# A change to a kernel

A Trainium2 kernel in Tile for eight cores. Each change is traced through the code before it is run; then its result is given, and at the end why.

## The inputs

From the reference program:

~~~python
kernel_name = 'mk_conv_seq_d2_conv_nchw384_70bf76'
~~~

The reference program's inputs, by name, type and shape, before any split over the cores:

~~~text
x: bfloat16 [8, 384, 32, 32]
L0_conv_w_qkv: bfloat16 [1152, 384]
L0_conv_b_qkv: bfloat16 [1152]
L0_conv_w_proj: bfloat16 [384, 384]
L0_conv_b_proj: bfloat16 [384]
L0_conv_g1: bfloat16 [384]
L0_conv_beta1: bfloat16 [384]
L0_conv_g2: bfloat16 [384]
L0_conv_beta2: bfloat16 [384]
L0_conv_w_fc1: bfloat16 [1536, 384]
L0_conv_b_fc1: bfloat16 [1536]
L0_conv_w_fc2: bfloat16 [384, 1536]
L0_conv_b_fc2: bfloat16 [384]
L1_conv_dw_w: bfloat16 [384, 1, 7, 7]
L1_conv_dw_b: bfloat16 [384]
L1_conv_ln_w: bfloat16 [384]
L1_conv_ln_b: bfloat16 [384]
L1_conv_w1: bfloat16 [384, 1536]
L1_conv_b1: bfloat16 [1536]
L1_conv_grn_gamma: bfloat16 [1536]
L1_conv_grn_beta: bfloat16 [1536]
L1_conv_w2: bfloat16 [1536, 384]
L1_conv_b2: bfloat16 [384]
~~~

## The kernel

This version passes the check below.

~~~python
from collections import deque
import concourse.bass as bass
from concourse import mybir
from concourse.libnrt import PhysicalAddress, get_dma_mask_from_physical, logical_to_physical_core_id
from concourse.masks import make_identity
BF = mybir.dt.bfloat16
F32 = mybir.dt.float32
I32 = mybir.dt.int32
ACT = mybir.ActivationFunctionType
OP = mybir.AluOpType
AX = mybir.AxisListType
ENG = mybir.EngineType
C = 384
HID = 1536
NT = 1024
HT = 512
SCALE = 48 ** -0.5
SAFE = 1e25
PW = 38
PR = 40
CHUNKS = ((0, 13), (13, 23), (23, 32))
def input_shard_spec():
    return {"x": (("core_a", "core_b", "hbm"), None, None, None)}
class Filler:
    def __init__(self):
        self.q = deque()
        self.budget = 0.0
        self.last = -100
    def add(self, cost, fn, dl, gap=0):
        self.q.append((cost, fn, dl, gap))
    def _pop(self, now):
        cost, fn, _, _ = self.q.popleft()
        fn()
        self.budget -= cost
        self.last = now
    def force(self, now):
        while any(u[2] <= now for u in self.q):
            self._pop(now)
    def pump(self, now):
        cum, need = 0.0, 0.0
        for cost, _, dl, _ in self.q:
            cum += cost
            need = max(need, cum / max(1, dl - now))
        self.budget = min(self.budget, 0.0) + need
        while self.q and self.budget > 0 and now - self.last >= self.q[0][3]:
            self._pop(now)
    def flush(self):
        while self.q:
            self._pop(0)
def kernel(tc, ins, outs):
    nc = tc.nc
    out = outs[0]
    V, S, G, T, SY = nc.vector, nc.scalar, nc.gpsimd, nc.tensor, nc.sync
    with tc.sbuf_pool(name="const", bufs=1) as cp, tc.sbuf_pool(name="main", bufs=1) as mp, \
            tc.tile_pool(name="dram", bufs=1, space=bass.MemoryType.DRAM) as dp:
        l0bg = tc.sbuf_pool(name="l0b", bufs=1, side="right")
        lb = l0bg.__enter__()
        l0ag = tc.sbuf_pool(name="l0a", bufs=1)
        la = l0ag.__enter__()
        pools = []
        def open_psum(name, **kw):
            g = tc.psum_pool(name=name, bufs=1, reuse_waits="tile")
            pools.append((g, g.__enter__(), kw))
        def close_psum():
            pools.pop()[0].__exit__(None, None, None)
        def mm(dt=F32):
            _, pool, kw = pools[-1]
            return pool.tile([128, 512], dt, name="mm", tag="mm", bufs=kw["mm"])
        open_psum("pa", mm=1)
        pa = pools[-1][1]
        x = mp.tile([128, 3, NT], BF, name="x")
        xin = ins["x"][0].rearrange("(t p) h w -> p t (h w)", p=128)
        stE = cp.tile([128, 128], BF, name="stE")
        V.memset(stE[:], 0.0)
        V.memset(stE[0:4, 48:49], 1.0)
        V.memset(stE[0:4, 112:113], 1.0)
        ones = cp.tile([128, 128], BF, name="ones")
        V.memset(ones[:], 1.0)
        bq = ins["L0_conv_b_qkv"]
        wqkv = la.tile([128, 3, 3 * C], BF, name="wqkv")
        wq_in = ins["L0_conv_w_qkv"]
        for q in range(2):
            SY.dma_start(out=x[:, :, q * 256:(q + 1) * 256], in_=xin[:, :, q * 256:(q + 1) * 256])
        S.dma_start(out=stE[8:11, :], in_=ins["L0_conv_g1"].rearrange("(t p) -> t p", p=128))
        S.dma_start(out=stE[11:14, :], in_=ins["L0_conv_beta1"].rearrange("(t p) -> t p", p=128))
        SY.dma_start_transpose(out=wqkv[:, :, C:2 * C], in_=wq_in[C:2 * C, :])
        SY.dma_start_transpose(out=wqkv[:, :, 0:C], in_=wq_in[0:C, :])
        for (r0, o0) in ((0, C), (4, 0)):
            G.dma_start(out=stE[r0:r0 + 4, :].rearrange("m (e s) -> m e s", s=64)[:, :, 0:48],
                        in_=bq[o0:o0 + C].rearrange("(m e d) -> m e d", e=2, d=48))
        SY.dma_start(out=x[:, :, HT:], in_=xin[:, :, HT:])
        SY.dma_start_transpose(out=wqkv[:, :, 2 * C:3 * C], in_=wq_in[2 * C:3 * C, :])
        S.preload_act_table_set("natural_log_exp_and_others")
        ident = cp.tile([128, 128], BF, name="ident")
        make_identity(nc, ident[:])
        epsc = {}
        for e in (1e-5, 1e-6):
            epsc[e] = cp.tile([128, 1], F32, name=f"eps{len(epsc)}")
            G.memset(epsc[e][:], e)
        wqk = la.tile([128, 3, 8, 2, 64], BF, name="wqk")
        for kt in range(3):
            G.memset(wqk[:, kt, :, :, 48:64], 0.0)
        vt = la.tile([128, 8, 8, 50], BF, name="vt")
        G.memset(vt[:, :, :, 48:50], 1.0)
        identf = cp.tile([128, 128], F32, name="identf")
        V.tensor_copy(out=identf[:], in_=ident[:])
        wproj = lb.tile([128, 3, C], BF, name="wproj")
        wf1 = lb.tile([128, 3, HID], BF, name="wf1")
        wf2 = lb.tile([128, 12, C], BF, name="wf2")
        w1 = cp.tile([128, 3, HID], BF, name="w1")
        w2 = cp.tile([128, 12, C], BF, name="w2")
        SY.dma_start_transpose(out=wproj[:], in_=ins["L0_conv_w_proj"][:, :])
        SY.dma_start_transpose(out=wf1[:], in_=ins["L0_conv_w_fc1"][:, :])
        SY.dma_start_transpose(out=wf2[:], in_=ins["L0_conv_w_fc2"][:, :])
        SY.dma_start(out=w1[:], in_=ins["L1_conv_w1"].rearrange("(t p) d -> p t d", p=128))
        SY.dma_start(out=w2[:], in_=ins["L1_conv_w2"].rearrange("(t p) d -> p t d", p=128))
        wsel = cp.tile([128, 12, 2, 7], BF, name="wsel")
        V.memset(wsel[:], 0.0)
        dw = ins["L1_conv_dw_w"].rearrange("(g c) o kh kw -> c g (o kh) kw", c=32)
        for s in range(4):
            for gy in range(2):
                if s + 4 * gy < 7:
                    SY.dma_start(out=wsel[32 * s:32 * s + 32, :, gy, :], in_=dw[:, :, s + 4 * gy, :])
        names = ["L0_conv_b_proj", "L0_conv_g2", "L0_conv_beta2", "L0_conv_b_fc1", "L0_conv_b_fc2", "L1_conv_dw_b",
                 "L1_conv_ln_w", "L1_conv_ln_b", "L1_conv_b1", "L1_conv_grn_gamma", "L1_conv_grn_beta", "L1_conv_b2"]
        vecin = {n: ins[n] for n in names}
        vecin["b_v"] = bq[2 * C:3 * C]
        names = ["b_v"] + names
        stA = cp.tile([128, 128], BF, name="stA")
        V.memset(stA[:], 0.0)
        col = {}
        r = 0
        for n in names:
            k = vecin[n].shape[0] // 128
            col[n] = r
            r += k
        yp = cp.tile([128, 3, PR, PW], BF, name="yp")
        def late_loads():
            for n in names:
                k = vecin[n].shape[0] // 128
                G.dma_start(out=stA[col[n]:col[n] + k, :], in_=vecin[n].rearrange("(t p) -> t p", p=128))
            G.memset(yp[:], 0.0)
        vecE = cp.tile([128, 32], F32, name="vecE")
        vecs = cp.tile([128, 128], F32, name="vecs")
        def vc(n, i):
            return vecs[:, col[n] + i: col[n] + i + 1]
        mask = cp.tile([128, 32], BF, name="mask")
        wc = cp.tile([128, 12, 14, 32], BF, name="wc")
        gbeta = cp.tile([128, 12], BF, name="gbeta")
        b2p = cp.tile([128, 3], F32, name="b2p")
        def late_vecs():
            tpA = mm(BF)
            T.transpose(tpA[:, 0:128], stA[:], ident[:])
            V.tensor_copy(out=vecs[:], in_=tpA[:, 0:128])
            V.tensor_copy(out=gbeta[:], in_=vecs[:, col["L1_conv_grn_beta"]:col["L1_conv_grn_beta"] + 12])
            G.tensor_tensor(out=mask[:], in0=ident[:, 0:32], in1=ident[:, 32:64], op=OP.add)
            G.tensor_tensor(out=mask[:], in0=mask[:], in1=ident[:, 64:96], op=OP.add)
            G.tensor_tensor(out=mask[:], in0=mask[:], in1=ident[:, 96:128], op=OP.add)
            for g in range(12):
                G.tensor_tensor(out=wc[:, g], in0=mask[:].unsqueeze(1).broadcast_to([128, 14, 32]),
                                in1=wsel[:, g].rearrange("p a b -> p (a b)").unsqueeze(2).broadcast_to([128, 14, 32]),
                                op=OP.mult)
        def emit_b2():
            ps = mm()
            for co in range(3):
                for k in range(12):
                    T.matmul(ps[:, co:co + 1], lhsT=w2[:, k, co * 128:(co + 1) * 128], rhs=gbeta[:, k:k + 1],
                             start=k == 0, stop=k == 11)
            V.tensor_tensor(out=b2p[:], in0=ps[:, 0:3], in1=vecs[:, col["L1_conv_b2"]:col["L1_conv_b2"] + 3], op=OP.add)
        def layernorm(n, src, dst, gcol, bcol, eps, alloc, act_help=False, split=False):
            st = {}
            def sums():
                st["ps"] = ps = alloc()
                for ct in range(3):
                    T.matmul(ps[:, 0:n], lhsT=ones[:], rhs=src(ct), start=ct == 0, stop=ct == 2)
                if not split:
                    cen()
            def cen():
                ps = st["ps"]
                st["xc"] = xc = mp.tile([128, 3, HT], BF, name="xc", tag="ln_xc", bufs=2)
                sq = mp.tile([128, 3, HT], BF, name="sq", tag="ln_sq", bufs=2)
                st["sq"] = sq
                for ct in range(3):
                    V.scalar_tensor_tensor(out=xc[:, ct, 0:n], in0=ps[:, 0:n], scalar=-1.0 / C, in1=src(ct), op0=OP.mult,
                                           op1=OP.add)
                    if act_help:
                        S.activation(out=sq[:, ct, 0:n], in_=xc[:, ct, 0:n], func=ACT.Square)
                    else:
                        V.tensor_tensor(out=sq[:, ct, 0:n], in0=xc[:, ct, 0:n], in1=xc[:, ct, 0:n], op=OP.mult)
            def sqs():
                st["ps2"] = ps2 = alloc()
                for ct in range(3):
                    T.matmul(ps2[:, 0:n], lhsT=ones[:], rhs=st["sq"][:, ct, 0:n], start=ct == 0, stop=ct == 2)
            def fin():
                xc, ps2 = st["xc"], st["ps2"]
                lnv = mp.tile([128, HT], F32, name="lnv", tag="ln_v", bufs=2)
                rs = mp.tile([128, HT], BF, name="rs", tag="ln_r", bufs=2)
                S.activation(out=lnv[:, 0:n], in_=ps2[:, 0:n], func=ACT.Ln, bias=epsc[eps][:], scale=1.0 / C)
                S.activation(out=rs[:, 0:n], in_=lnv[:, 0:n], func=ACT.Exp, scale=-0.5)
                for ct in range(3):
                    V.tensor_tensor(out=xc[:, ct, 0:n], in0=xc[:, ct, 0:n], in1=rs[:, 0:n], op=OP.mult)
                    if act_help and ct == 1:
                        S.activation(out=dst(ct), in_=xc[:, ct, 0:n], func=ACT.Identity, scale=gcol(ct), bias=bcol(ct))
                    else:
                        V.tensor_scalar(out=dst(ct), in0=xc[:, ct, 0:n], scalar1=gcol(ct), scalar2=bcol(ct), op0=OP.mult,
                                        op1=OP.add)
            return (sums, cen, sqs, fin) if split else (sums, sqs, fin)
        xn = mp.tile([128, 3, NT], BF, name="xn")
        qk = la.tile([128, 8, NT], BF, name="qk")
        h = lb.tile([128, 12, HT], BF, name="h")
        ot = lb.tile([128, 3, NT], BF, name="ot")
        otok = la.tile([128, 4, C], BF, name="otok")
        db = mp.tile([128, 2, 2, 4, 2, 4], F32, name="db")
        sl = [slice(0, HT), slice(HT, NT)]
        ordered = tc.manual_schedule(engines={ENG.PE, ENG.Activation, ENG.Pool})
        ordered.__enter__()
        wt = mm()
        def warm(n):
            for _ in range(n):
                T.matmul(wt[:].rearrange("p (a b) -> p a b", b=128), lhsT=ones[:],
                         rhs=ones[:].unsqueeze(1).broadcast_to([128, 4, 128]), start=True, stop=True)
        def al0():
            return pa.tile([128, 2, HT], F32, name="s", tag="s", bufs=3)[:, 0]
        def alo():
            return pa.tile([128, 512], F32, name="o", tag="o", bufs=1)
        def ln1(t, n, alloc, help_, split=False):
            return layernorm(n, lambda ct: x[:, ct, t:t + n], lambda ct: xn[:, ct, t:t + n],
                             lambda ct: vecE[:, 8 + ct:9 + ct], lambda ct: vecE[:, 11 + ct:12 + ct], 1e-5, alloc, help_, split)
        def wqk_copy(m, eng):
            o0 = 96 * m
            for kt in range(3):
                eng(out=wqk[:, kt, m, :, 0:48], in_=wqkv[:, kt, o0:o0 + 96].rearrange("p (e d) -> p e d", d=48))
        la1, lb1, lc1 = ln1(0, 256, al0, True), ln1(256, 256, al0, True), ln1(HT, HT, alo, False, True)
        warm(5)
        la1[0]()
        lb1[0]()
        warm(2)
        la1[1]()
        lb1[1]()
        tpE = pa.tile([128, 2, HT], BF, name="s", tag="s", bufs=3)
        T.transpose(tpE[:, 0, 0:128], stE[:], ident[:])
        V.tensor_copy(out=vecE[:], in_=tpE[:, 0, 0:32])
        dve_order = tc.manual_schedule(engines={ENG.DVE})
        lc1[0]()
        dve_order.__enter__()
        la1[2]()
        lb1[2]()
        for m in (4, 0, 5, 1, 6, 2, 7, 3):
            wqk_copy(m, G.tensor_copy)
        late_loads()
        warm(5)
        def qk_part(m, t, n, alloc=mm):
            ps = alloc()
            for kt in range(3):
                T.matmul(ps[:, 0:n], lhsT=wqk[:, kt, m].rearrange("p e d -> p (e d)"), rhs=xn[:, kt, t:t + n], start=kt == 0,
                         stop=kt == 2)
            bcol = (m - 4) if m >= 4 else 4 + m
            V.tensor_scalar(out=qk[:, m, t:t + n], in0=ps[:, 0:n], scalar1=vecE[:, bcol:bcol + 1], scalar2=None, op0=OP.add)
        def qk_unit(m, f):
            qk_part(m, f * HT, HT)
        def v_unit(t):
            ps = mm()
            for kt in range(3):
                T.matmul(ps[:, 0:C], lhsT=xn[:, kt, t * 128:(t + 1) * 128], rhs=wqkv[:, kt, 2 * C:3 * C],
                         start=kt == 0, stop=kt == 2)
            V.tensor_copy(out=vt[:, t, :, 0:48], in_=ps[:, 0:C].rearrange("p (h d) -> p h d", h=8))
        qk_part(4, 0, 256, al0)
        warm(3)
        qk_part(4, 256, 256, al0)
        warm(2)
        qk_unit(0, 0)
        lc1[1]()
        dve_order.__exit__(None, None, None)
        def fallback(qb):
            with tc.For_i(0, 4, hint_engines=()) as p:
                kc = la.tile([128, NT], BF, name="kc", tag="kc", bufs=1)
                qc = la.tile([128, HT], BF, name="qc", tag="qc", bufs=1)
                vcur = la.tile([128, 8, 2, 50], BF, name="vcur", tag="vcur", bufs=1)
                V.tensor_copy(out=kc[:], in_=qk[:, bass.ds(p + 4, 1), :].rearrange("p o n -> p (o n)"))
                V.tensor_copy(out=qc[:], in_=qk[:, bass.ds(p, 1), sl[qb]].rearrange("p o n -> p (o n)"))
                V.tensor_copy(out=vcur[:], in_=vt[:, :, bass.ds(p * 2, 2), :])
                rm = la.tile([128, 8], F32, name="rm", tag="rm", bufs=1)
                for e in range(2):
                    hp = slice(64 * e, 64 * e + 48)
                    for t in range(4):
                        two = la.tile([128, 2], F32, name="two", tag="two", bufs=2)
                        for kh in range(2):
                            ps = mm()
                            T.matmul(ps[:], lhsT=qc[hp, t * 128:(t + 1) * 128], rhs=kc[hp, sl[kh]], start=True, stop=True)
                            V.tensor_reduce(out=two[:, kh:kh + 1], in_=ps[:], axis=AX.X, op=OP.max)
                        V.tensor_reduce(out=rm[:, e * 4 + t:e * 4 + t + 1], in_=two[:], axis=AX.X, op=OP.max, negate=True)
                ps = mm()
                T.transpose(ps[0:8, 0:128], rm[:], identf[:])
                rmT = la.tile([8, 128], BF, name="rmT", tag="rmT", bufs=1)
                V.tensor_copy(out=rmT[:], in_=ps[0:8, 0:128])
                for e in range(2):
                    SY.dma_start(out=qc[64 * e + 48:64 * e + 49, :].rearrange("o (t q) -> o t q", t=4),
                                 in_=rmT[4 * e:4 * e + 4, :])
                for e in range(2):
                    hp = slice(64 * e, 64 * e + 49)
                    Pf = la.tile([128, 8, HT], BF, name="Pf", tag="Pf", bufs=1)
                    for kt in range(8):
                        ps = mm()
                        T.matmul(ps[:], lhsT=kc[hp, kt * 128:(kt + 1) * 128], rhs=qc[hp, :], start=True, stop=True)
                        S.activation(out=Pf[:, kt], in_=ps[:], func=ACT.Exp, scale=SCALE)
                    o = mm()
                    ov = o[:].rearrange("p (q d) -> p q d", d=128)
                    for q in range(4):
                        for kt in range(8):
                            T.matmul(ov[:, q, 0:49], lhsT=Pf[:, kt, q * 128:(q + 1) * 128],
                                     rhs=vcur[:, kt, e, 0:49],
                                     start=kt == 0, stop=kt == 7)
                    rf = la.tile([128, 4, 1], F32, name="rf", tag="rf", bufs=2)
                    V.reciprocal(out=rf[:], in_=ov[:, :, 48:49])
                    V.tensor_tensor(out=otok[:, :, bass.ds(p * 96 + e * 48, 48)], in0=ov[:, :, 0:48],
                                    in1=rf[:].broadcast_to([128, 4, 48]), op=OP.mult)
        def av_groups(qb, p, P):
            o = pa.tile([128, 2, 4, 64], F32, name="o", tag="o", bufs=1)
            for e in range(2):
                for q in range(4):
                    for kt in range(8):
                        T.matmul(o[:, e, q, 0:49], lhsT=P[:, kt, e, q * 128:(q + 1) * 128],
                                 rhs=vt[:, kt, 2 * p + e, 0:49], start=kt == 0, stop=kt == 7)
                    if e == 0 or q < 3:
                        yield
            V.tensor_copy(out=db[:, qb, 0, p], in_=o[:, :, :, 48])
            V.reciprocal(out=db[:, qb, 1, p], in_=db[:, qb, 0, p])
            for e in range(2):
                V.tensor_tensor(out=otok[:, :, p * 96 + e * 48:p * 96 + e * 48 + 48], in0=o[:, e, :, 0:48],
                                in1=db[:, qb, 1, p, e].unsqueeze(2).broadcast_to([128, 4, 48]), op=OP.mult)
        def flag_max(qb):
            dm = mp.tile([128, 1], F32, name=f"dm{qb}")
            V.tensor_reduce(out=dm[:], in_=db[:, qb].rearrange("p k a e q -> p (k a e q)"), axis=AX.X, op=OP.max)
            return dm
        def flag_calc(qb, dm):
            nT = mm()
            T.transpose(nT[0:1, 0:128], dm[:], identf[:])
            nm2 = mp.tile([1, 1], F32, name=f"nm{qb}")
            V.tensor_reduce(out=nm2[:], in_=nT[0:1, 0:128], axis=AX.X, op=OP.max)
            flag = mp.tile([1, 1], I32, name=f"flag{qb}")
            V.tensor_scalar(out=flag[:], in0=nm2[:], scalar1=SAFE, scalar2=None, op0=OP.is_gt)
            return flag
        def guard(qb, flag):
            fv = nc.values_load(flag[0:1, 0:1], engines=[ENG.PE, ENG.Activation, ENG.DVE, ENG.SP, ENG.Pool], min_val=0, max_val=1,
                                skip_runtime_bounds_check_because="a comparison result")
            with tc.If(fv != 0):
                fallback(qb)
        def o_transpose(qb, ct):
            tp = mm(BF)
            for q in range(4):
                T.transpose(tp[:, q * 128:(q + 1) * 128], otok[:, q, ct * 128:(ct + 1) * 128], ident[:])
            V.tensor_scalar(out=ot[:, ct, sl[qb]], in0=tp[:], scalar1=vc("b_v", ct), scalar2=None, op0=OP.add)
        def proj(f, co):
            ps = mm()
            for kt in range(3):
                T.matmul(ps[:], lhsT=wproj[:, kt, co * 128:(co + 1) * 128], rhs=ot[:, kt, sl[f]], start=kt == 0, stop=kt == 2)
            V.scalar_tensor_tensor(out=x[:, co, sl[f]], in0=ps[:], scalar=vc("L0_conv_b_proj", co), in1=x[:, co, sl[f]],
                                   op0=OP.add, op1=OP.add)
        def fc1(f, m, alloc):
            ps = alloc()
            for kt in range(3):
                T.matmul(ps[:], lhsT=wf1[:, kt, m * 128:(m + 1) * 128], rhs=xn[:, kt, sl[f]], start=kt == 0, stop=kt == 2)
            return ps
        def fc1_pre(m, alloc=mm):
            ps = fc1(0, m, alloc)
            V.tensor_scalar(out=h[:, m], in0=ps[:], scalar1=vc("L0_conv_b_fc1", m), scalar2=None, op0=OP.add)
        def fc2(f, co):
            ps = mm()
            for k in range(12):
                T.matmul(ps[:], lhsT=wf2[:, k, co * 128:(co + 1) * 128], rhs=h[:, k], start=k == 0, stop=k == 11)
            V.scalar_tensor_tensor(out=yp[:, co, 3 + 16 * f:19 + 16 * f, 3:35],
                                   in0=ps[:].rearrange("p (r w) -> p r w", w=32), scalar=vc("L0_conv_b_fc2", co),
                                   in1=x[:, co, sl[f]].rearrange("p (r w) -> p r w", w=32), op0=OP.add, op1=OP.add)
        def ln2(f, alloc):
            return layernorm(HT, lambda ct: x[:, ct, sl[f]], lambda ct: xn[:, ct, sl[f]],
                             lambda ct: vc("L0_conv_g2", ct), lambda ct: vc("L0_conv_beta2", ct), 1e-5, alloc)
        fl = Filler()
        fl.add(0.8, lambda: qk_unit(5, 0), 3)
        fl.add(0.8, lambda: qk_unit(1, 0), 4)
        fl.add(0.8, lc1[2], 4)
        fl.add(0.0, lc1[3], 4)
        for t in range(4):
            fl.add(0.6, lambda t=t: v_unit(t), 8, 1)
        fl.add(0.8, lambda: qk_unit(4, 1), 8)
        fl.add(0.8, lambda: qk_unit(5, 1), 12)
        for t in range(4, 8):
            fl.add(0.6, lambda t=t: v_unit(t), 12)
        for p in range(2, 4):
            fl.add(0.8, lambda p=p: qk_unit(4 + p, 0), 8 * p)
            fl.add(0.8, lambda p=p: qk_unit(p, 0), 8 * p)
            fl.add(0.8, lambda p=p: qk_unit(4 + p, 1), 8 * p + 4)
        fl.add(0.3, late_vecs, 26)
        for p in range(4):
            fl.add(0.8, lambda p=p: qk_unit(p, 1), 32 + 2 * p)
        slots = [(s, kt) for k0 in (0, 4) for s in (0, 1) for kt in range(k0, k0 + 4)]
        slots += [(s, kt) for s in range(2, 8) for kt in range(8)]
        avs = {12 + i: (0, 2) for i in range(4)}
        for s in range(1, 7):
            for i in range(1, 8):
                avs[8 * (s + 1) + i] = (s, 2 if i == 4 else 1)
        for i in range(1, 8):
            avs[32 + i] = (3, 2 if i < 5 else 0)
        Ps, avg = {}, {}
        for now2 in range(0, 64, 2):
            sts = []
            fl.force(now2 + 1)
            for now in (now2, now2 + 1):
                st, kt = slots[now]
                qb, p = st // 4, st % 4
                if st not in Ps:
                    Ps[st] = la.tile([128, 8, 2, HT], BF, name="P", tag="P", bufs=2)
                    avg[st] = av_groups(qb, p, Ps[st])
                s = pa.tile([128, 2, HT], F32, name="s", tag="s", bufs=3)
                sts.append(s)
                for e in range(2):
                    T.matmul(s[:, e], lhsT=qk[64 * e:64 * e + 48, 4 + p, kt * 128:(kt + 1) * 128],
                             rhs=qk[64 * e:64 * e + 48, p, sl[qb]], start=True, stop=True)
            for now, s in zip((now2, now2 + 1), sts):
                S.activation(out=Ps[slots[now][0]][:, slots[now][1]], in_=s[:], func=ACT.Exp, scale=SCALE)
            fl.pump(now2)
            for now in (now2, now2 + 1):
                if now in avs:
                    for _ in range(avs[now][1]):
                        next(avg[avs[now][0]], None)
            fl.pump(now2 + 1)
            now = now2
            if now == 36:
                dm = flag_max(0)
            if now == 38:
                flag0 = flag_calc(0, dm)
            if now == 42:
                guard(0, flag0)
                for ct in range(3):
                    fl.add(0.3, lambda ct=ct: o_transpose(0, ct), 44)
                for co in range(3):
                    fl.add(0.8, lambda co=co: proj(0, co), 47, 1 if co == 0 else 0)
                a, b, c = ln2(0, mm)
                fl.add(0.8, a, 49, 1)
                fl.add(0.8, b, 52, 3)
                fl.add(0.0, c, 53, 1)
                for m in range(6):
                    fl.add(0.8, lambda m=m: fc1_pre(m), 64, 3 if m == 0 else 0)
        fl.flush()
        def fc1_gelu(f, m, alloc):
            ps = fc1(f, m, alloc)
            S.activation(out=h[:, m], in_=ps[:], func=ACT.Gelu, bias=vc("L0_conv_b_fc1", m))
        fc1_pre(6, mm)
        for _ in avg[7]:
            pass
        dm = flag_max(1)
        close_psum()
        open_psum("pb", mm=8)
        fc1_pre(7, mm)
        fc1_pre(8, mm)
        flag1 = flag_calc(1, dm)
        for m in range(9, 12):
            fc1_pre(m, mm)
        guard(1, flag1)
        S.preload_act_table_set("gelu_and_others")
        for i in range(4):
            S.activation(out=h[:, 3 * i:3 * i + 3], in_=h[:, 3 * i:3 * i + 3], func=ACT.Gelu)
        S.preload_act_table_set("natural_log_exp_and_others")
        for ct in range(3):
            o_transpose(1, ct)
        for co in range(3):
            proj(1, co)
        a, b, c = ln2(1, mm)
        a()
        fc2(0, 0)
        b()
        c()
        S.preload_act_table_set("gelu_and_others")
        fc2(0, 1)
        fc2(0, 2)
        D = dp.tile([C, PR * PW], BF, name="ypd")
        Dw = D[:].rearrange("(t p) n -> p t n", p=128)
        Dr = D[:].rearrange("(g c) n -> c g n", c=32)
        def ypd_write(co, r0, r1):
            SY.dma_start(out=Dw[:, co, r0 * PW:r1 * PW], in_=yp[:, co, r0:r1].rearrange("p r w -> p (r w)"))
        l0ag.__exit__(None, None, None)
        l1ag = tc.sbuf_pool(name="l1a", bufs=1)
        qa = l1ag.__enter__()
        ccA = qa.tile([128, 12, 17 * PW], BF, name="ccA")
        ccB = qa.tile([128, 12, 23 * PW], BF, name="ccB")
        G.memset(ccA[96:128, :, 16 * PW:17 * PW], 0.0)
        for co in range(3):
            ypd_write(co, 0, 19)
        for s in range(4):
            nr = 17 if s < 3 else 16
            SY.dma_start(out=ccA[32 * s:32 * s + 32, :, 0:nr * PW], in_=Dr[:, :, s * PW:(s + nr) * PW])
        for m in range(12):
            fc1_gelu(1, m, mm)
        for co in range(3):
            fc2(1, co)
            ypd_write(co, 19, PR)
        for (c0, c1) in ((13, 27), (27, 36)):
            for s in range(4):
                SY.dma_start(out=ccB[32 * s:32 * s + 32, :, (c0 - 13) * PW:(c1 - 13) * PW],
                             in_=Dr[:, :, (c0 + s) * PW:(c1 + s) * PW])
        z = qa.tile([128, 3, NT], BF, name="z")
        y1 = qa.tile([128, 12, NT], BF, name="y1")
        gss = mp.tile([128, 12, 3], F32, name="gss")
        def conv(ci, ct):
            r0, r1 = CHUNKS[ci]
            n = (r1 - r0) * 32
            src, base = (ccA, 0) if ci == 0 else (ccB, 13)
            ps = mm()
            for gi in range(14):
                gy, dx = gi // 7, gi % 7
                for j in range(4):
                    sv = src[:, ct * 4 + j, :].rearrange("p (r w) -> p r w", w=PW)
                    a0 = r0 - base + 4 * gy
                    T.matmul(ps[32 * j:32 * j + 32, 0:n], lhsT=wc[:, ct * 4 + j, gi, :],
                             rhs=sv[:, a0:a0 + r1 - r0, dx:dx + 32],
                             start=gi == 0, stop=gi == 13, tile_position=(0, 32 * j))
            V.tensor_scalar(out=z[:, ct, r0 * 32:r1 * 32], in0=ps[:, 0:n], scalar1=vc("L1_conv_dw_b", ct), scalar2=None, op0=OP.add)
        def ln3(ci):
            r0, r1 = CHUNKS[ci]
            t = slice(r0 * 32, r1 * 32)
            return layernorm((r1 - r0) * 32, lambda ct: z[:, ct, t], lambda ct: xn[:, ct, t],
                             lambda ct: vc("L1_conv_ln_w", ct), lambda ct: vc("L1_conv_ln_b", ct), 1e-6, mm)
        def w1_mm(ci, m):
            r0, r1 = CHUNKS[ci]
            n = (r1 - r0) * 32
            ps = mm()
            for kt in range(3):
                T.matmul(ps[:, 0:n], lhsT=w1[:, kt, m * 128:(m + 1) * 128], rhs=xn[:, kt, r0 * 32:r1 * 32], start=kt == 0, stop=kt == 2)
            return ps
        def w1_act(ci, m, ps):
            r0, r1 = CHUNKS[ci]
            n = (r1 - r0) * 32
            S.activation(out=y1[:, m, r0 * 32:r1 * 32], in_=ps[:, 0:n], func=ACT.Gelu, bias=vc("L1_conv_b1", m))
            junk = mp.tile([128, HT], BF, name="junk", tag="junk", bufs=3)
            ys, acc = y1[:, m, r0 * 32:r1 * 32], gss[:, m, ci:ci + 1]
            if ci < 2 and m % 3 == 1:
                jp = mp.tile([128, HT], BF, name="junkp", tag="junkp", bufs=2)
                G.tensor_tensor(out=jp[:, 0:n], in0=ys, in1=ys, op=OP.mult)
                V.tensor_scalar(out=junk[:, 0:n], in0=jp[:, 0:n], scalar1=1.0, scalar2=0.0, op0=OP.mult, op1=OP.add, accum_out=acc)
            else:
                V.scalar_tensor_tensor(out=junk[:, 0:n], in0=ys, scalar=1.0, in1=ys, op0=OP.mult, op1=OP.mult, accum_out=acc)
        lnA, lnB, lnC = ln3(0), ln3(1), ln3(2)
        for ct in range(3):
            conv(0, ct)
        S.preload_act_table_set("natural_log_exp_and_others")
        conv(1, 0)
        lnA[0]()
        conv(1, 1)
        lnA[1]()
        lnA[2]()
        conv(1, 2)
        conv(2, 0)
        lnB[0]()
        conv(2, 1)
        lnB[1]()
        lnB[2]()
        conv(2, 2)
        pend = [(m, w1_mm(0, m)) for m in range(2)]
        lnC[0]()
        pend += [(m, w1_mm(0, m)) for m in range(2, 5)]
        lnC[1]()
        lnC[2]()
        S.preload_act_table_set("gelu_and_others")
        for (m, ps) in pend:
            w1_act(0, m, ps)
        for m in range(5, 12):
            w1_act(0, m, w1_mm(0, m))
        for ci in (1, 2):
            for m in range(12):
                w1_act(ci, m, w1_mm(ci, m))
        emit_b2()
        gs = mp.tile([128, 12], F32, name="gs")
        V.tensor_reduce(out=gs[:], in_=gss[:], axis=AX.X, op=OP.add)
        gx = mp.tile([128, 12], F32, name="gx")
        gsum = mp.tile([128, 1], F32, name="gsum")
        S.preload_act_table_set("sqrt_and_others")
        S.activation(out=gx[:], in_=gs[:], func=ACT.Sqrt, accum_out=gsum[:])
        onesf = cp.tile([128, 128], F32, name="onesf")
        G.memset(onesf[:], 1.0 / HID)
        ps = mm()
        T.matmul(ps[:, 0:1], lhsT=onesf[:], rhs=gsum[:], start=True, stop=True)
        gd = mp.tile([128, 1], F32, name="gd")
        V.tensor_scalar(out=gd[:], in0=ps[:, 0:1], scalar1=1e-6, scalar2=None, op0=OP.add)
        V.reciprocal(out=gd[:], in_=gd[:])
        gsc = mp.tile([128, 12], F32, name="gsc")
        V.scalar_tensor_tensor(out=gsc[:], in0=gx[:], scalar=gd[:], in1=vecs[:, col["L1_conv_grn_gamma"]:col["L1_conv_grn_gamma"] + 12],
                               op0=OP.mult, op1=OP.mult)
        V.tensor_scalar(out=gsc[:], in0=gsc[:], scalar1=1.0, scalar2=None, op0=OP.add)
        for k in range(12):
            if k % 3 == 2:
                S.mul(out=w2[:, k], in_=w2[:, k], mul=gsc[:, k:k + 1])
            else:
                V.tensor_scalar(out=w2[:, k], in0=w2[:, k], scalar1=gsc[:, k:k + 1], scalar2=None, op0=OP.mult)
        ordered.__exit__(None, None, None)
        l0bg.__exit__(None, None, None)
        l1bg = tc.sbuf_pool(name="l1b", bufs=1, side="right")
        qp = l1bg.__enter__()
        recv = qp.tile([128, 6, 7, HT], BF, name="recv")
        ob = qp.tile([128, 6, HT], BF, name="ob")
        def chip_pa(arm, rank):
            node = arm.pa.node_id
            lg = arm.logical - arm.logical % 8 + rank
            return PhysicalAddress.from_phys(logical_to_physical_core_id(lg, node, trn_type="TRN2"), node)
        pieces = [(0, 0, 256), (0, 256, 256)] + [(i, 0, HT) for i in range(1, 6)]
        with tc.collective(replica_groups=[list(range(8))], shared_outs=[recv[:]], sems=len(pieces)) as cl:
            for pi, (i, off, n) in enumerate(pieces):
                hf, co = i // 3, i % 3
                t0 = hf * HT + off
                r0, nr = t0 // 32, n // 32
                ps = mm()
                for k in range(12):
                    T.matmul(ps[:, 0:n], lhsT=w2[:, k, co * 128:(co + 1) * 128], rhs=y1[:, k, t0:t0 + n], start=k == 0, stop=k == 11)
                V.scalar_tensor_tensor(out=ob[:, i, off:off + n].rearrange("p (r w) -> p r w", w=32),
                                       in0=ps[:, 0:n].rearrange("p (r w) -> p r w", w=32), scalar=b2p[:, co:co + 1],
                                       in1=yp[:, co, 3 + r0:3 + r0 + nr, 3:35], op0=OP.add, op1=OP.add)
                ov = out[:, co * 128:(co + 1) * 128, r0:r0 + nr, :].rearrange("b p h w -> p b (h w)")
                for arm in tc.SwitchCoreId([ENG.Pool, ENG.SP]):
                    rk = arm.logical % 8
                    pa0 = chip_pa(arm, 0)
                    if rk:
                        cl.remote_dma(recv[:, i, rk - 1, off:off + n], ob[:, i, off:off + n], remote_sem=cl.sems[pi], pid=pa0.pnc,
                                      routing_id=pa0.rid, dma_engine_mask=get_dma_mask_from_physical(arm.pa.phys, pa0.phys))
                    else:
                        if pi == 0:
                            cl.wait_entry_barrier(synchronizes=[recv[:]])
                        tot = 0
                        for q in range(1, 8):
                            tot += bin(get_dma_mask_from_physical(chip_pa(arm, q).phys, pa0.phys)).count("1")
                        SY.dma_start(out=ov[:, 0:1], in_=ob[:, i:i + 1, off:off + n])
                        cl.wait_inc(cl.sems[pi], tot, acquire=[recv[:, i, :, off:off + n]])
                        SY.dma_start(out=ov[:, 1:8], in_=recv[:, i, :, off:off + n])
        l1bg.__exit__(None, None, None)
        l1ag.__exit__(None, None, None)
        close_psum()
~~~

## The check

Each version is built for the chip and then run in the instruction-level simulator with its race detector on. The run must end, and the outputs must be finite and agree with the reference within bounds. A version can fail by a data race, a semaphore race, a deadlock, NaN or inf, wrong values, a read of memory that it has not written, or a refusal by the build. The simulator fills memory that was never written with NaN and refuses most reads of bytes that still belong to an earlier tile. Tile gives a tile its slot at its first write; tiles of one tag take their slots in the order in which the code first writes them, while other ready work may be reordered; a deadlock over slots is found when the kernel is built.

## Change 1, to the kernel above

~~~diff
--- before.py
+++ after.py
@@ -36,13 +36,14 @@
     def force(self, now):
         while any(u[2] <= now for u in self.q):
             self._pop(now)
-    def pump(self, now):
+    def pump(self, now, most):
         cum, need = 0.0, 0.0
         for cost, _, dl, _ in self.q:
             cum += cost
             need = max(need, cum / max(1, dl - now))
         self.budget = min(self.budget, 0.0) + need
-        while self.q and self.budget > 0 and now - self.last >= self.q[0][3]:
+        while self.q and self.budget > 0 and most > 0 and now - self.last >= self.q[0][3]:
+            most -= self.q[0][0] > 0
             self._pop(now)
     def flush(self):
         while self.q:
@@ -191,12 +192,15 @@
                 st["ps2"] = ps2 = alloc()
                 for ct in range(3):
                     T.matmul(ps2[:, 0:n], lhsT=ones[:], rhs=st["sq"][:, ct, 0:n], start=ct == 0, stop=ct == 2)
-            def fin():
-                xc, ps2 = st["xc"], st["ps2"]
-                lnv = mp.tile([128, HT], F32, name="lnv", tag="ln_v", bufs=2)
+            def rstd():
+                ps2 = st["ps2"]
+                lnv = mp.tile([128, HT], F32, name="lnv", tag="ln_v", bufs=1)
                 rs = mp.tile([128, HT], BF, name="rs", tag="ln_r", bufs=2)
                 S.activation(out=lnv[:, 0:n], in_=ps2[:, 0:n], func=ACT.Ln, bias=epsc[eps][:], scale=1.0 / C)
                 S.activation(out=rs[:, 0:n], in_=lnv[:, 0:n], func=ACT.Exp, scale=-0.5)
+                st["rs"] = rs
+            def apply():
+                xc, rs = st["xc"], st["rs"]
                 for ct in range(3):
                     V.tensor_tensor(out=xc[:, ct, 0:n], in0=xc[:, ct, 0:n], in1=rs[:, 0:n], op=OP.mult)
                     if act_help and ct == 1:
@@ -204,7 +208,10 @@
                     else:
                         V.tensor_scalar(out=dst(ct), in0=xc[:, ct, 0:n], scalar1=gcol(ct), scalar2=bcol(ct), op0=OP.mult,
                                         op1=OP.add)
-            return (sums, cen, sqs, fin) if split else (sums, sqs, fin)
+            def fin():
+                rstd()
+                apply()
+            return (sums, cen, sqs, fin, rstd, apply) if split else (sums, sqs, fin)
         xn = mp.tile([128, 3, NT], BF, name="xn")
         qk = la.tile([128, 8, NT], BF, name="qk")
         h = lb.tile([128, 12, HT], BF, name="h")
@@ -230,25 +237,29 @@
             o0 = 96 * m
             for kt in range(3):
                 eng(out=wqk[:, kt, m, :, 0:48], in_=wqkv[:, kt, o0:o0 + 96].rearrange("p (e d) -> p e d", d=48))
-        la1, lb1, lc1 = ln1(0, 256, al0, True), ln1(256, 256, al0, True), ln1(HT, HT, alo, False, True)
+        la1, lb1, lc1 = ln1(0, 256, al0, True, True), ln1(256, 256, al0, True, True), ln1(HT, HT, alo, False, True)
         warm(5)
         la1[0]()
+        la1[1]()
         lb1[0]()
+        lb1[1]()
         warm(2)
-        la1[1]()
-        lb1[1]()
+        la1[2]()
+        lb1[2]()
         tpE = pa.tile([128, 2, HT], BF, name="s", tag="s", bufs=3)
         T.transpose(tpE[:, 0, 0:128], stE[:], ident[:])
+        la1[4]()
         V.tensor_copy(out=vecE[:], in_=tpE[:, 0, 0:32])
+        lb1[4]()
         dve_order = tc.manual_schedule(engines={ENG.DVE})
         lc1[0]()
         dve_order.__enter__()
-        la1[2]()
-        lb1[2]()
+        la1[5]()
+        lb1[5]()
         for m in (4, 0, 5, 1, 6, 2, 7, 3):
             wqk_copy(m, G.tensor_copy)
         late_loads()
-        warm(5)
+        warm(6)
         def qk_part(m, t, n, alloc=mm):
             ps = alloc()
             for kt in range(3):
@@ -259,15 +270,13 @@
         def qk_unit(m, f):
             qk_part(m, f * HT, HT)
         def v_unit(t):
-            ps = mm()
+            ps = alo()
             for kt in range(3):
                 T.matmul(ps[:, 0:C], lhsT=xn[:, kt, t * 128:(t + 1) * 128], rhs=wqkv[:, kt, 2 * C:3 * C],
                          start=kt == 0, stop=kt == 2)
             V.tensor_copy(out=vt[:, t, :, 0:48], in_=ps[:, 0:C].rearrange("p (h d) -> p h d", h=8))
         qk_part(4, 0, 256, al0)
-        warm(3)
         qk_part(4, 256, 256, al0)
-        warm(2)
         qk_unit(0, 0)
         lc1[1]()
         dve_order.__exit__(None, None, None)
@@ -298,18 +307,19 @@
                                  in_=rmT[4 * e:4 * e + 4, :])
                 for e in range(2):
                     hp = slice(64 * e, 64 * e + 49)
-                    Pf = la.tile([128, 8, HT], BF, name="Pf", tag="Pf", bufs=1)
-                    for kt in range(8):
-                        ps = mm()
-                        T.matmul(ps[:], lhsT=kc[hp, kt * 128:(kt + 1) * 128], rhs=qc[hp, :], start=True, stop=True)
-                        S.activation(out=Pf[:, kt], in_=ps[:], func=ACT.Exp, scale=SCALE)
-                    o = mm()
+                    o = alo() if qb == 0 else mm()
                     ov = o[:].rearrange("p (q d) -> p q d", d=128)
-                    for q in range(4):
+                    for qh in range(2):
+                        Pf = la.tile([128, 8, 256], BF, name="Pf", tag="Pf", bufs=1)
                         for kt in range(8):
-                            T.matmul(ov[:, q, 0:49], lhsT=Pf[:, kt, q * 128:(q + 1) * 128],
-                                     rhs=vcur[:, kt, e, 0:49],
-                                     start=kt == 0, stop=kt == 7)
+                            ps = mm()
+                            T.matmul(ps[:, 0:256], lhsT=kc[hp, kt * 128:(kt + 1) * 128], rhs=qc[hp, qh * 256:(qh + 1) * 256],
+                                     start=True, stop=True)
+                            S.activation(out=Pf[:, kt], in_=ps[:, 0:256], func=ACT.Exp, scale=SCALE)
+                        for q in range(2):
+                            for kt in range(8):
+                                T.matmul(ov[:, 2 * qh + q, 0:49], lhsT=Pf[:, kt, q * 128:(q + 1) * 128],
+                                         rhs=vcur[:, kt, e, 0:49], start=kt == 0, stop=kt == 7)
                     rf = la.tile([128, 4, 1], F32, name="rf", tag="rf", bufs=2)
                     V.reciprocal(out=rf[:], in_=ov[:, :, 48:49])
                     V.tensor_tensor(out=otok[:, :, bass.ds(p * 96 + e * 48, 48)], in0=ov[:, :, 0:48],
@@ -379,51 +389,51 @@
         fl.add(0.8, lambda: qk_unit(1, 0), 4)
         fl.add(0.8, lc1[2], 4)
         fl.add(0.0, lc1[3], 4)
-        for t in range(4):
-            fl.add(0.6, lambda t=t: v_unit(t), 8, 1)
+        fl.add(0.6, lambda: v_unit(0), 6, 1)
+        fl.add(0.6, lambda: v_unit(1), 6)
         fl.add(0.8, lambda: qk_unit(4, 1), 8)
+        fl.add(0.6, lambda: v_unit(2), 10)
         fl.add(0.8, lambda: qk_unit(5, 1), 12)
-        for t in range(4, 8):
-            fl.add(0.6, lambda t=t: v_unit(t), 12)
-        for p in range(2, 4):
-            fl.add(0.8, lambda p=p: qk_unit(4 + p, 0), 8 * p)
-            fl.add(0.8, lambda p=p: qk_unit(p, 0), 8 * p)
-            fl.add(0.8, lambda p=p: qk_unit(4 + p, 1), 8 * p + 4)
-        fl.add(0.3, late_vecs, 26)
+        fl.add(0.6, lambda: v_unit(3), 14)
+        fl.add(0.6, lambda: v_unit(4), 14)
+        fl.add(0.8, lambda: qk_unit(6, 0), 16)
+        fl.add(0.6, lambda: v_unit(5), 16)
+        fl.add(0.8, lambda: qk_unit(2, 0), 16)
+        fl.add(0.6, lambda: v_unit(6), 18)
+        fl.add(0.6, lambda: v_unit(7), 18)
+        fl.add(0.8, lambda: qk_unit(6, 1), 20)
+        fl.add(0.8, lambda: qk_unit(7, 0), 24)
+        fl.add(0.8, lambda: qk_unit(3, 0), 24)
+        fl.add(0.3, late_vecs, 28)
+        fl.add(0.8, lambda: qk_unit(7, 1), 28)
         for p in range(4):
-            fl.add(0.8, lambda p=p: qk_unit(p, 1), 32 + 2 * p)
+            fl.add(0.8, lambda p=p: qk_unit(p, 1), 32 + 3 * p)
         slots = [(s, kt) for k0 in (0, 4) for s in (0, 1) for kt in range(k0, k0 + 4)]
         slots += [(s, kt) for s in range(2, 8) for kt in range(8)]
-        avs = {12 + i: (0, 2) for i in range(4)}
-        for s in range(1, 7):
-            for i in range(1, 8):
-                avs[8 * (s + 1) + i] = (s, 2 if i == 4 else 1)
-        for i in range(1, 8):
-            avs[32 + i] = (3, 2 if i < 5 else 0)
+        av_at = [a + i // 2 for a in (18, 23, 28, 33) for i in range(8)] + [44 + (i * 6) // 8 for i in range(8)] + [51 + (i * 7) // 8 for i in range(8)]
+        av_at += [59 + i // 2 for i in range(8)]
+        avs = {}
+        for i, at in enumerate(av_at):
+            avs.setdefault(at, []).append(i // 8)
         Ps, avg = {}, {}
-        for now2 in range(0, 64, 2):
+        for now in range(0, 64, 2):
             sts = []
-            fl.force(now2 + 1)
-            for now in (now2, now2 + 1):
-                st, kt = slots[now]
+            fl.force(now + 1)
+            for st, kt in slots[now:now + 2]:
                 qb, p = st // 4, st % 4
                 if st not in Ps:
-                    Ps[st] = la.tile([128, 8, 2, HT], BF, name="P", tag="P", bufs=2)
+                    Ps[st] = la.tile([128, 8, 2, HT], BF, name="P", tag="P", bufs=3)
                     avg[st] = av_groups(qb, p, Ps[st])
                 s = pa.tile([128, 2, HT], F32, name="s", tag="s", bufs=3)
                 sts.append(s)
                 for e in range(2):
                     T.matmul(s[:, e], lhsT=qk[64 * e:64 * e + 48, 4 + p, kt * 128:(kt + 1) * 128],
                              rhs=qk[64 * e:64 * e + 48, p, sl[qb]], start=True, stop=True)
-            for now, s in zip((now2, now2 + 1), sts):
-                S.activation(out=Ps[slots[now][0]][:, slots[now][1]], in_=s[:], func=ACT.Exp, scale=SCALE)
-            fl.pump(now2)
-            for now in (now2, now2 + 1):
-                if now in avs:
-                    for _ in range(avs[now][1]):
-                        next(avg[avs[now][0]], None)
-            fl.pump(now2 + 1)
-            now = now2
+            for (st, kt), s in zip(slots[now:now + 2], sts):
+                S.activation(out=Ps[st][:, kt], in_=s[:], func=ACT.Exp, scale=SCALE)
+            fl.pump(now + 1, 2 if now < 18 else 1)
+            for a in avs.get(now, []) + avs.get(now + 1, []):
+                next(avg[a], None)
             if now == 36:
                 dm = flag_max(0)
             if now == 38:
@@ -431,29 +441,27 @@
             if now == 42:
                 guard(0, flag0)
                 for ct in range(3):
-                    fl.add(0.3, lambda ct=ct: o_transpose(0, ct), 44)
+                    fl.add(0.3, lambda ct=ct: o_transpose(0, ct), 48 + ct)
                 for co in range(3):
-                    fl.add(0.8, lambda co=co: proj(0, co), 47, 1 if co == 0 else 0)
+                    fl.add(0.8, lambda co=co: proj(0, co), 54)
                 a, b, c = ln2(0, mm)
-                fl.add(0.8, a, 49, 1)
-                fl.add(0.8, b, 52, 3)
-                fl.add(0.0, c, 53, 1)
-                for m in range(6):
-                    fl.add(0.8, lambda m=m: fc1_pre(m), 64, 3 if m == 0 else 0)
+                fl.add(0.8, a, 56, 1)
+                fl.add(0.8, b, 60, 3)
+                fl.add(0.0, c, 62, 1)
         fl.flush()
         def fc1_gelu(f, m, alloc):
             ps = fc1(f, m, alloc)
             S.activation(out=h[:, m], in_=ps[:], func=ACT.Gelu, bias=vc("L0_conv_b_fc1", m))
-        fc1_pre(6, mm)
+        fc1_pre(0, mm)
         for _ in avg[7]:
             pass
         dm = flag_max(1)
         close_psum()
         open_psum("pb", mm=8)
-        fc1_pre(7, mm)
-        fc1_pre(8, mm)
+        for m in range(1, 6):
+            fc1_pre(m, mm)
         flag1 = flag_calc(1, dm)
-        for m in range(9, 12):
+        for m in range(6, 12):
             fc1_pre(m, mm)
         guard(1, flag1)
         S.preload_act_table_set("gelu_and_others")
@@ -530,7 +538,7 @@
             r0, r1 = CHUNKS[ci]
             n = (r1 - r0) * 32
             S.activation(out=y1[:, m, r0 * 32:r1 * 32], in_=ps[:, 0:n], func=ACT.Gelu, bias=vc("L1_conv_b1", m))
-            junk = mp.tile([128, HT], BF, name="junk", tag="junk", bufs=3)
+            junk = mp.tile([128, HT], BF, name="junk", tag="junk", bufs=2)
             ys, acc = y1[:, m, r0 * 32:r1 * 32], gss[:, m, ci:ci + 1]
             if ci < 2 and m % 3 == 1:
                 jp = mp.tile([128, HT], BF, name="junkp", tag="junkp", bufs=2)
~~~

### Trace

Step 1. Hunks in order.
- `pump(now, most)`: pops are capped by a count that zero-cost units do not reduce.
- `layernorm`: `fin` is split into `rstd` and `apply`; tag `ln_v` goes from 2 bufs to 1; the split form returns six functions.
- LN1 prologue: `la1` and `lb1` become split, with new indices; `warm` counts change.
- `v_unit` moves from PSUM tag `mm` to tag `o` (1 buf).
- `fallback`: `Pf` is halved to [128, 8, 256] with a `qh` loop; `o` comes from `alo()` when `qb == 0`.
- Filler list: new order and deadlines. New `av_at`. `P` goes from 2 bufs to 3. One pump per pair of slots.
- The `now == 42` block: new deadlines, and `fc1_pre` leaves the loop. The tail runs m = 0, 1..5, 6..11.
- Tag `junk` goes from 3 bufs to 2.

Step 2. Does SBUF still hold everything? Bytes per partition, padded to 32.
- const: four 256 (1024), eps 64, identf 512, w1 and w2 18432, wsel 352, yp 9120, vecE 128, vecs 512, mask 64, wc 10752, gbeta and b2p 64, onesf 512. Sum 41536.
- main: x, xn, ln_xc×2, ln_sq×2 make 24576; ln_v 2048; ln_r 2048; db 512; dm/nm/flag 192; gss 160; junk 2048; junkp 2048; small ones 256. Sum 33888.
- l0b: 2304 + 9216 + 9216 + 12288 + 6144 = 39168.
- l0a: wqkv 6912, wqk 6144, vt 6400, qk 16384, otok 3072, kc 2048, qc 1024, vcur 1600, rm/two/rmT 352, Pf 4096, rf 64, P 3×16384 = 49152. Sum 97248.
The total is 211840. The Trainium skill's SBUF page gives about 208 KiB usable, so about 1,000 bytes remain. It fits unless the builder reserves more than that unseen. The layer 1 phase needs 41536 + 33888 + 67200 + 49152 = 191776, which is smaller.

Step 3. PSUM banks in `pa`: mm 1, s 3×2, o 1, which is 8. Nothing is added.

Step 4. Are the split indices right? The tuple is `(sums, cen, sqs, fin, rstd, apply)`. `la1[0]`, `[1]`, `[2]`, `[4]`, `[5]` are each called once and in that order, and so are `lb1`'s. `lc1[2]` is `sqs` and `lc1[3]` is `fin`, as before. `st["rs"]` is set in `rstd`, ahead of `apply`. `apply` needs `vecE`, whose copy stands above `la1[5]()`.

Step 5. Slots in the prologue. Tag s: la sums #1, lb sums #2, la sqs #3, lb sqs #4 (waits for la `cen`, already issued), tpE #5 (waits for lb `cen`), qk_part #6 (waits for la `rstd`), #7 (waits for lb `rstd`). Every wait points back in code order, also on ordered PE and ACT. With `ln_v` at one buf, la's Ln and Exp precede lb's Ln on ACT. rs has 2 bufs: lc's rs waits for la `apply`, issued earlier. xc #3 in `lc1[1]` likewise waits for la `apply`, earlier in the ordered DVE stretch. `wt` is last written by `warm(6)`, and the next mm tile, `qk_unit(0, 0)`, follows it.

Step 6. Can `v_unit` on tag o meet an open accumulator of `av_groups`? That would put a PE wait ahead of the matmuls that release the slot. The first av is at 18. v6 and v7 have deadline 18, and `fl.force(now + 1)` at now = 18 pops everything due by 19 before `next(avg[a], None)`. So all eight v units precede av0. On the early side, `lc1[2]` takes o after `cen` has read lc's sums, and `lc1[3]` stands in the FIFO queue before `v_unit(0)`. No overlap, and `vt` is complete for av0.

Step 7. av groups by hand. Eight groups have seven yields, so eight nexts finish a generator, copies included. Loop trips: av0 at 18, 20; av1 at 22, 24, 26 (entries 23..26); av2 at 28, 30; av3 at 32, 34, 36; av4 at 44..48 (49 is handled at 48); av5 at 50..56; av6 at 58, 60, 62; av7 after the loop. No two are open at once on tag o. Scores exist before use: P0 and P1 end at slots 11 and 15, P2 at 23, P3 at 31, P4 at 39, P5 at 47, P6 at 55, P7 at 63. Each ends before its av begins.

Step 8. P with three slots: P3 at slot 24 needs av0 (done 20), P4 at 32 needs av1 (26), P5 at 40 needs av2 (30), P6 at 48 needs av3 (36), P7 at 56 needs av4 (48). ACT never waits for a later PE instruction.

Step 9. qk deadlines against first reads. Slot 4 needs 5,0 and 1,0 (3, 4). Slot 8 needs 4,1 (8), and xn's upper half comes from `lc1[3]` (4). Slot 12 needs 5,1 (12); 16 needs 6,0 and 2,0 (16); 20 needs 6,1 (20); 24 needs 7,0 and 3,0 (24); 28 needs 7,1 (28). Slots 32, 40, 48, 56 need (p,1) at 32, 35, 38, 41. `force` runs ahead of the score matmuls. The cap in `pump` can only delay a unit until `force`, which has no cap.

Step 10. Is `otok` overwritten before half 0 is transposed? av4's final copy at now = 48 writes columns 0:96. `o_transpose(0, 0)` has deadline 48 and (0, 1) has 49; `force(49)` at now = 48 pops both before the nexts. (0, 2) is due at 50, and columns 256 and above are first touched by av6 at 62. The old half is read in time.

Step 11. Guard 0. `flag_max(0)` at 36 follows av3's last next in the same trip, so `db[:, 0]` is full. At 42 tag o is free: av3 is done and av4 starts at 44. In `fallback`, `o` (tag o) stays open across both `qh` while `ps` cycles on the single mm slot, so no self-wait. For qb 1, mm has 8 slots. `ov[:, 2 * qh + q]` covers 0..3, and `Pf[:, kt, q * 128...]` stays within 256. Each start=True group in that bank ends before the next starts, so cleared written-bits hurt no open sum. The second Pf waits for earlier PE reads.

Step 12. Tail of half 0. ln2 units are due at 56, 60, 62, and `force(63)` at now = 62 empties them, so xn exists before `fc1_pre(0, mm)`. No other mm user stands between `b` and `c`. h is filled for m = 0, 1..5, 6..11, all twelve, before the Gelu pass. The `pb` tiles reuse pa's banks under tile waits, and their earlier readers are issued already.

Step 13. `junk` is never read, so two slots release after each write; jp is first written on ordered Pool. `late_vecs` at 28 precedes the first `vc` use after 42.

Step 14. No slot wait points forward, and every read has its writer ahead of it. The riskiest new access is `v_unit` on the one-buffer tag o, closed by `fl.force(now + 1)` at 18. The `otok` reuse is closed by the same call at 48. What remains is the SBUF margin of about 1,000 bytes, exposed only to an unseen reservation. The forecast is a pass.

Verdict before the run: it passes the check (chance of passing: 88 in 100).

### Result

The version passed the check.

## Why change 1 passed

A near version deadlocked:

~~~text
concourse.bass_interp.DeadlockException: Deadlock detected!
Tile o_1038 (needed by I-953, BassTileConditionalBlock from kernel.py::356) is waiting for a slot of tag 'o' (without tag= or offset=, a tile's tag is its name) of pool 'pa' (bufs=1); all of that tag's slots are held by o_929.
If the tiles on a line above must be live at the same time, raise bufs= for their tag or give some of them another tag.
Core 0, ins I-1211, InstMatmult from kernel.py::430 deadlocked waiting for instruction I-953, BassTileConditionalBlock from kernel.py::356 to start in instruction I-1211
[cut]
~~~

From that version to this one:

~~~diff
--- before.py
+++ after.py
@@ -411,5 +411,5 @@
         slots = [(s, kt) for k0 in (0, 4) for s in (0, 1) for kt in range(k0, k0 + 4)]
         slots += [(s, kt) for s in range(2, 8) for kt in range(8)]
-        av_at = [a + i // 2 for a in (18, 23, 28, 33) for i in range(8)] + [a + (i * 7) // 8 for a in (43, 51) for i in range(8)]
+        av_at = [a + i // 2 for a in (18, 23, 28, 33) for i in range(8)] + [44 + (i * 6) // 8 for i in range(8)] + [51 + (i * 7) // 8 for i in range(8)]
         av_at += [59 + i // 2 for i in range(8)]
         avs = {}
~~~

The riskiest place is PSUM tag `o` of pool `pa`, with one slot. Change 1 gives it a new user inside the conditional block: `o = alo() if qb == 0 else mm()` in `fallback(0)`, traced by `guard(0, flag0)` at now = 42. No `av_groups` tile may be half filled there. The line that ensures this is `[44 + (i * 6) // 8 for i in range(8)]`: av3 finishes at now = 36 and av4 first writes at now = 44.

The near version used `a + (i * 7) // 8` with a = 43. Its first two entries are both 43, and `avs.get(now + 1, [])` serves them at now = 42, just before the guard. Two of av4's eight nexts had run, so its tile held the slot. It is the only tag `o` tile begun and not finished at that point, so it is `o_929`. The block needed `o_1038` before it could start. The matmuls that finish av4 follow the block in the ordered PE stream, and the copies that release the tile follow them. The message shows both halves: the block waits for tag 'o', and a Matmult waits for the block. The rule comes from the message and the code: a conditional block is scheduled as one unit, so a slot it needs cannot be freed by work ordered after it.

On a chip. No chip run of this version is shown, and a pass in the simulator leaves that open.

The trace in hindsight. The forecast was right. One figure is false, without effect: Step 2 says it pads to 32 bytes, but its 67200 for the layer 1 pool leaves `ccA` (15504) and `ccB` (20976) unpadded. Padded, the pool is 67232 and that phase 191808, still smaller than 211840. Step 11 decided it: "av3 is done and av4 starts at 44" is exactly what the near version breaks. Step 7 supplies the counts, and they recount: av3 ends at 36, av4 runs 44 to 48. Step 14 ranks `v_unit` on tag `o` as riskiest; that order is sound, but the near version failed at the guard. Step 2 rested on an unseen reservation; its 211840 bytes recount, and the pass settles that the builder finds room. The run also settles that the build finds no slot cycle. Whether the checked inputs ever take the fallback branch is not shown.

To carry over. When a tile inside a Tile conditional block moves to a one-slot tag shared with a generator spread over loop trips, list which generator steps have run when the block is traced, pair lookahead included. If the generator's remaining steps are ordered after the block, it must have released its tile or not yet written it.
